# A change to a kernel

A Trainium2 kernel in raw Bass. Each change is traced through the code before it is run; then its result is given, and at the end why.

## The inputs

The reference program's inputs, by name, type and shape:

~~~text
x: float32 [6250, 256]
src: int32 [206250]
dst: int32 [206250]
edge_attr_16: float32 [206250, 16]
edge_attr_4: float32 [206250, 4]
edge_weight: float32 [206250]
L0_gnn_W_self: float32 [256, 256]
L0_gnn_W_neighbor: float32 [256, 256]
L0_gnn_bias: float32 [256]
L1_gnn_W_up0: float32 [64, 64]
L1_gnn_W_up1: float32 [64, 64]
L1_gnn_M1: float32 [16, 64]
L1_gnn_M2: float32 [64, 64]
L1_gnn_M3: float32 [64, 64]
L1_gnn_M4: float32 [64, 256]
L1_gnn_W_lin0: float32 [64, 64]
L1_gnn_W_lin1: float32 [64, 64]
L1_gnn_Wsc0: float32 [64, 64]
L1_gnn_Wsc1: float32 [64, 64]
L1_gnn_Wc0: float32 [64, 5]
L1_gnn_Wc1: float32 [64, 4]
L1_gnn_WB0: float32 [64, 64]
L1_gnn_WB1: float32 [64, 64]
L1_gnn_gamma0: float32 [64]
L1_gnn_beta0: float32 [64]
L1_gnn_gamma1: float32 [64]
~~~

## The kernel

This version passes the check below. Parts that the changes do not touch are left out, as marked.

~~~python
from contextlib import ExitStack
import concourse.bass as bass
from concourse import mybir
F32 = mybir.dt.float32
I32 = mybir.dt.int32
ALU = mybir.AluOpType
ACT = mybir.ActivationFunctionType
AX_X = mybir.AxisListType.X
ds = bass.ds
P = 128
N = 6250
E = 206250
D = 256
C = 64
R = 16
EPS = 1e-5
G = 4
# ... lines 18 to 26 left out
T = 50
NPAD = T * P
LAST = N - (T - 2) * P
NCH = 5
TC = T // NCH
H = T // 2
HN = H * P
NT = T - 1
BN = 320
assert T == NCH * TC and TC % 2 == 0 and 0 < LAST < P and NT < ROUNDS - 1
assert NU % 2 == 0 and SROWS * 4 == NSC and SC // 2 < ETAIL < SC
def bc(ap, axis, n):
    ap = ap.unsqueeze(axis)
    shape = list(ap.shape)
    shape[axis] = n
    return ap.to_broadcast(shape)
def build(nc, x, src, dst, attr16, attr4, weight, w_self, w_nb, bias, w_up0, w_up1, m1, m2, m3, m4,
# ... lines 44 to 46 left out
    x2_tab = nc.dram_tensor("x2_tab", [NPAD, D], F32).ap()
# ... lines 48 to 70 left out
    def rows(tab, t, n):
        return tab[ds(t * P, n * P), :].rearrange("(t p) d -> p t d", p=P)
    with ExitStack() as ctx:
        def sb(name, shape, dt=F32):
            return ctx.enter_context(nc.sbuf_tensor(name, shape, dt))
        def sem(name):
            return ctx.enter_context(nc.semaphore(name))
        acc = sb("acc", [P, 4, NPAD])
# ... lines 79 to 81 left out
        ones = sb("ones", [P, P])
# ... lines 83 to 95 left out
        gb_sb = sb("gb_sb", [P, 3, C])
# ... lines 97 to 105 left out
        eps_sb = sb("eps_sb", [P, 1])
        small = sb("small", [P, 32])
        ps = ctx.enter_context(nc.psum_tensor("ps", [P, 8, 512], F32))
        X = acc[:, 2:4, :].rearrange("p q n -> p (q n)").rearrange("p (t d) -> p t d", d=D)
# ... lines 110 to 167 left out
        with nc.Block() as block:
            @block.sync
            def _(sp):
# ... lines 171 to 189 left out
                for c in range(NCH):
                    sp.wait_ge(s_h, (c + 1) * TC)
                    sp.dma_start(rows(h_tab, c * TC, TC), h_st[:, c * TC:(c + 1) * TC, :]).then_inc(s_hst, 16)
                    if c == 0:
                        sp.wait_ge(s_fill, 16 * 5)
                        for tab, of in tails:
                            if len(tab.shape) == 1:
                                sp.dma_start(tab[0:ETAIL].unsqueeze(0), of[E0:E].unsqueeze(0)).then_inc(s_tail, 16)
                            else:
                                sp.dma_start(tab[0:ETAIL, :], of[E0:E, :]).then_inc(s_tail, 16)
                sp.wait_ge(s_hst, 16 * NCH)
                sp.wait_ge(s_tail, 16 * 5)
            @block.gpsimd
            def _(pool):
                nc.gpsimd.iota(win_i, pattern=[[1, WU]], base=0, channel_multiplier=0).then_inc(s_id, 1)
                nc.gpsimd.memset(ident[:, :], 0.0).then_inc(s_id, 1)
                nc.gpsimd.memset(ones[:, :], 1.0).then_inc(s_id, 1)
                pool.wait_ge(s_id, 3)
                nc.gpsimd.affine_select(out=ident[:, :], in_=ident[:, :], compare_op=ALU.not_equal, fill=1.0, base=0,
                                        pattern=[[-1, P]], channel_multiplier=1).then_inc(s_id, 1)
                nc.gpsimd.tensor_copy(win[:, :], win_i).then_inc(s_id, 1)
                zeroed = (m4_sb, up_sb, sc_sb, lin_sb, wb_sb)
                for tile in zeroed:
                    nc.gpsimd.memset(tile[:], 0.0).then_inc(s_id, 1)
                pool.wait_ge(s_id, 5 + len(zeroed))
                for to, of in wts2:
                    pool.dma_start(to, of).then_inc(s_wts2, 16)
                nc.gpsimd.memset(acc[:, 0:2, :], 0.0).then_inc(s_acc0, 1)
                pool.wait_ge(s_wts2, 16 * len(wts2))
            @block.scalar
            def _(act):
                act.wait_ge(s_zw, 1)
                for tab, of in tails:
                    flat = tab if len(tab.shape) == 1 else tab.rearrange("e f -> (e f)")
                    n = 1 if len(tab.shape) == 1 else tab.shape[1]
                    fill = neg if tab is dst_tail else cst[:, 0:8].bitcast(I32) if tab is src_tail else cst[:, 0:8 * n]
                    act.dma_start(flat.rearrange("(p f) -> p f", p=P), fill).then_inc(s_fill, 16)
                for to, of in wts:
                    act.dma_start(to, of).then_inc(s_wts, 16)
                for c in range(NCH):
                    t0 = c * TC
                    act.wait_ge(s_ln, c + 1)
                    nc.scalar.activation(rstd[:, t0:t0 + TC], lnt[:, 5, :], ACT.Sqrt, bias=eps_sb[:, 0:1],
                                         scale=1.0 / D).then_inc(s_sq, 1)
                    act.wait_ge(s_nb, c + 1)
                    with act.Fori(0, 2) as i:
                        for m in range(TC // 2):
                            t = i * (TC // 2) + (t0 + m)
                            nc.scalar.activation(row(h_st[:, ds(t, 1), :]), row(X[:, ds(t, 1), :]), ACT.Relu,
                                                 bias=nbias[:, ds(t, 1)], scale=rstd[:, ds(t, 1)]).then_inc(s_h, 1)
                act.wait_ge(s_wts, 16 * len(wts))
            @block.vector
            def _(dve):
                count = [0]
                def step(ins):
                    count[0] += 1
                    ins.then_inc(s_v0, 1)
                    dve.wait_ge(s_v0, count[0])
# ... lines 248 to 254 left out
                for c in range(NCH):
                    t0 = c * TC
                    dve.wait_ge(s_xin[c], 16 * (1 + (c == NCH - 1 and c * TC < T - 2)))
                    with dve.Fori(0, 2) as i:
                        for m in range(TC // 2):
                            t = i * (TC // 2) + (t0 + m)
                            nc.vector.bn_stats(row(mv[:, ds(t, 1), :]), row(X[:, ds(t, 1), :])).then_inc(s_bn, 1)
                    dve.wait_ge(s_bn, t0 + TC)
# ... lines 263 to 272 left out
                nc.vector.tensor_reduce(high, chk_i, AX_X, ALU.max).then_inc(s_v0, 1)
                nc.vector.tensor_reduce(low, chk_i, AX_X, ALU.min).then_inc(s_v0, 1)
                count[0] += 3
                dve.wait_ge(s_v0, count[0])
# ... lines 277 to 286 left out
                nc.vector.tensor_tensor(high_u, high_u, low_u, ALU.add).then_inc(s_v0, 1)
                count[0] += 1
                step(nc.vector.tensor_tensor(bad, bad, low, ALU.add))
                nc.vector.tensor_reduce(small[0:SROWS, 21:22], bad, AX_X, ALU.add).then_inc(s_v0, 1)
                count[0] += 1
                step(nc.vector.tensor_reduce(small[0:SROWS, 20:21], high_u, AX_X, ALU.add))
                nc.vector.tensor_tensor(small[0:SROWS, 20:21], small[0:SROWS, 20:21], small[0:SROWS, 21:22], ALU.add).then_inc(s_chk, 1)
# ... lines 294 to 298 left out
                nc.vector.tensor_scalar(small[:, 24:26], small[:, 22:24], -1.0, 1.0, ALU.mult, ALU.add).then_inc(s_v0, 1)
# ... lines 300 to 305 left out
            def _(pe):
                pe.wait_ge(s_id, 5)
                pe.wait_ge(s_first, 1)
                nc.tensor.matmul(ps[:, 5, 0:NSC], ones[0:1, :], base_f[0:1, :], start=True, stop=True).then_inc(s_bps, 1)
                pe.wait_ge(s_chk, 1)
                nc.tensor.matmul(ps[:, 4, 0:2], ones[0:SROWS, :], small[0:SROWS, 20:22], start=True, stop=True).then_inc(s_cnt, 1)
# ... lines 312 to 329 left out
        def edge_syms(ph):
            return dict(
                idx=[sem(f"idx{ph}_{s}") for s in range(2)],
                edge=[sem(f"edge{ph}_{s}") for s in range(2)],
                rad=[sem(f"rad{ph}_{s}") for s in range(2)],
                rad_used=[sem(f"rad_used{ph}_{s}") for s in range(2)],
                got=[[sem(f"got{ph}_{s}{j}") for j in range(2)] for s in range(2)],
                rel=sem(f"rel{ph}"), eq=sem(f"eq{ph}"),
                hot=[sem(f"hot{ph}_{s}") for s in range(2)],
                summed=[[sem(f"summed{ph}_{s}{j}") for j in range(2)] for s in range(2)],
                added=[sem(f"added{ph}_{j}") for j in range(2)],
                base=sem(f"base{ph}"),
# ... lines 342 to 346 left out
        def load_units(sp, layer, S, edge_views, rad_of, rad_to, edge_used, load_tile=None):
# ... lines 348 to 400 left out
        def hot_steps(dve, S, u, use, s, layer):
            def step_rel():
                dve.wait_ge(S["edge"][s], use * 32 + 32)
                base = (bc(base_f[:, ds(u * 2, 1)], 2, G).to_broadcast([P, 2, G]), bc(base_f[:, ds(u * 2, 2)], 2, G))[layer]
                nc.vector.tensor_tensor(rel.rearrange("p (j g) -> p j g", j=2), dsti[:, s, :].rearrange("p (j g) -> p j g", j=2),
                                        base, ALU.subtract).then_inc(S["rel"], 1)
            def step_eq(gu):
# ... lines 408 to 411 left out
                nc.vector.tensor_tensor(to, bc(win[:, 0:w], 1, 8), bc(rel, 2, w), ALU.is_equal).then_inc(S["eq"], 1)
            def step_hot(gu):
                dve.wait_ge(S["eq"], gu + 1)
                if layer == 0:
                    dve.wait_ge(S["summed"][s][1], use)
                    nc.vector.tensor_tensor(hot_u[:, s, :, :], eq_u, bc(wgt[:, s, :], 2, WU), ALU.mult).then_inc(S["hot"][s], 1)
# ... lines 418 to 424 left out
        def set_base(dve, S, layer, pz):
            w = float((WU, W)[layer])
            nc.vector.tensor_scalar(base_f[:, :], base_f[:, :], w, None, ALU.add).then_inc(S["base"], 1)
            nc.vector.tensor_scalar(base_i[:, :], base_i[:, :], w, None, ALU.add).then_inc(S["base"], 1)
            dve.wait_ge(S["base"], pz * 2 + 4)
        def first_base(dve, S, layer):
            nc.vector.tensor_scalar(base_f[:, :], base0_f[:, :], small[:, 24 + layer:25 + layer], None, ALU.mult).then_inc(S["base"], 1)
            dve.wait_ge(S["base"], 1)
            nc.vector.tensor_copy(base_i[:, :], base_f[0:1, :]).then_inc(S["base"], 1)
            dve.wait_ge(S["base"], 2)
# ... lines 435 to 444 left out
        with nc.Block() as block:
            @block.sync
            def _(sp):
                def load_tile(k, pz):
                    sp.wait_ge(tile_x1, pz * NT + k)
                    if isinstance(k, int):
                        sp.dma_start(xt_in[0:LAST, :], x[k * P:N, :]).then_inc(tile_in, 16)
                    else:
                        sp.dma_start(xt_in, x[ds(k * P, P), :]).then_inc(tile_in, 16)
                    sp.dma_start(ht_in, h_tab[ds(k * P, P), :]).then_inc(tile_in, 16)
                load_units(sp, 0, S, ((dsti, dst_u), (wgt, w_u)), lambda u: unit_of(a16_u, u),
                           lambda s: attr[:, s, :].rearrange("p (j n) -> p j n", j=2), [S["hot"]], load_tile)
            @block.gpsimd
            def _(pool):
                gather_units(pool, 0, S, h_tab, S["summed"], 2)
            @block.vector
            def _(dve):
                first_base(dve, S, 0)
                with dve.Fori(0, passes(dve, 0)) as pz:
# ... lines 464 to 466 left out
                    def unit(k, s, last=False, tile=False):
# ... lines 468 to 475 left out
                        nc.vector.tensor_tensor(to, to, ps[:, 6 + s, 0:2 * WU].rearrange("p (h w) -> p h w", h=2),
                                                ALU.add).then_inc(S["added"][s], 1)
                        if tile:
                            done = pz * NT + k
                            if s == 0:
                                dve.wait_ge(tile_tp, done + 1)
                                dve.wait_ge(tile_self, done)
                                nc.vector.tensor_copy(hT, ps[:, 4, 0:D]).then_inc(tile_ht, 1)
                            else:
                                dve.wait_ge(tile_self, done + 1)
                                nc.vector.tensor_tensor(row(X[:, ds(k, 1), :]), xt_in, ps[:, 5, 0:D], ALU.add).then_inc(tile_x1, 1)
# ... lines 487 to 503 left out
            def _(pe):
# ... lines 505 to 519 left out
                def tile_part(k, s):
                    done = pz * NT + k
                    if s == 0:
                        pe.wait_ge(tile_in, done * 32 + 32)
                        pe.wait_ge(tile_ht, done)
# ... lines 525 to 527 left out
                    else:
                        pe.wait_ge(tile_ht, done + 1)
                        pe.wait_ge(tile_x1, done)
                        nc.tensor.matmul(ps[:, 5, 0:D], ones[0:1, :], bias_sb[:, :], start=True, stop=False)
                        for b in range(2):
                            mm = nc.tensor.matmul(ps[:, 5, 0:D], hT[:, b * P:(b + 1) * P], ws_sb[:, b, :], start=False, stop=(b == 1))
# ... lines 534 to 565 left out
            @block.scalar
            def _(act):
                with act.Fori(0, passes(act, 0)) as pz:
                    with act.Fori(0, ROUNDS) as k:
                        for s in range(2):
                            use = pz * ROUNDS + k
                            gu = pz * NU + k * 2 + s
                            act.wait_ge(z1_ready, gu + 1)
                            act.wait_ge(z2_ready, gu)
                            nc.scalar.activation(r1, ps[:, 1, :], ACT.Silu).then_inc(r1_ready, 1)
                            act.wait_ge(z2_ready, gu + 1)
                            act.wait_ge(z3_ready, gu)
                            nc.scalar.activation(r2, ps[:, 2, :], ACT.Silu).then_inc(r2_ready, 1)
                            act.wait_ge(z3_ready, gu + 1)
                            act.wait_ge(r3_stored[s], use * 16)
                            nc.scalar.activation(r3[:, s, :], ps[:, 3, :], ACT.Silu).then_inc(r3_ready, 1)
                            act.wait_ge(r3_ready, gu + 1)
                            act.dma_start(r3_tab[ds(k * 2 + s, 1), :, :].rearrange("o p n -> (o p) n"), r3[:, s, :]).then_inc(r3_stored[s], 16)
                    for s in range(2):
                        act.wait_ge(r3_stored[s], pz * (16 * ROUNDS) + 16 * ROUNDS)
        t_clr = sem("t_clr")
        t_agg = sem("t_agg")
        t_x2 = sem("t_x2")
        t_bn, t_v, t_ln, t_sq, t_nb = (sem(n) for n in ("t_bn", "t_v", "t_ln", "t_sq", "t_nb"))
        t_h = sem("t_h")
        t_tp = sem("t_tp")
        t_ht = sem("t_ht")
        t_up_ps = sem("t_up_ps")
# ... lines 594 to 599 stand in the diff
        def flat(ap):
            return ap.rearrange("p t d -> p (t d)")
        with nc.Block() as block:
            def store(sp, c):
                sp.wait_ge(t_ht, (c + 1) * PC)
                sp.dma_start(h2t_tab[:, c * TC * D:(c + 1) * TC * D],
                             h2t[:, c % 2].rearrange("p t d -> p (t d)")).then_inc(t_st[0][c % 2], 16)
                sp.wait_ge(t_up, (c + 1) * PC)
                sp.dma_start(rows(up_tab, c * TC, TC), ups[:, c % 2]).then_inc(t_st[1][c % 2], 16)
            @block.sync
            def _(sp):
                for c in range(NCH):
                    sp.wait_ge(t_x2, (c + 1) * PC)
                    sp.dma_start(rows(x2_tab, c * TC, TC), X[:, c * TC:(c + 1) * TC, :]).then_inc(t_x2st, 16)
                    if c >= 1:
                        store(sp, c - 1)
                store(sp, NCH - 1)
                sp.wait_ge(t_x2st, 16 * NCH)
# ... lines 618 to 623 stand in the diff
                    for n in range(PC):
                        pair = c * PC + n
                        if pair >= 2:
                            pe.wait_ge(t_x2, pair - 1)
                        for half in range(2):
                            for k in range(2):
                                mm = nc.tensor.matmul(ps[:, pair % 2, half * D:(half + 1) * D],
                                                      acc[:, k, ds((pair * 2 + half) * P, P)], wn_sb[:, k, :],
                                                      start=(k == 0), stop=(k == 1))
                        mm.then_inc(t_agg, 1)
                neighbors(0)
                for c in range(NCH):
                    if c + 1 < NCH:
                        neighbors(c + 1)
                    for n in range(PC + 1):
                        if n < PC:
                            pair = c * PC + n
                            pe.wait_ge(t_h, pair * 4 + 4)
# ... lines 642 to 657 left out
            @block.vector
            def _(dve):
                count = [0]
                def step(ins):
                    count[0] += 1
                    ins.then_inc(t_v, 1)
                    dve.wait_ge(t_v, count[0])
                nc.vector.memset(X[:, T - 1, :], 0.0).then_inc(t_clr, 1)
                nc.vector.memset(small[:, 0:1], 0.0).then_inc(t_clr, 1)
                dve.wait_ge(t_clr, 2)
                nc.vector.memset(small[0:LAST, 0:1], 1.0).then_inc(t_clr, 1)
                dve.wait_ge(t_clr, 3)
                nc.vector.tensor_scalar(X[:, T - 2, :], X[:, T - 2, :], small[:, 0:1], None, ALU.mult).then_inc(t_clr, 1)
                nc.vector.tensor_scalar(m4_sb[:, :, 2, :], m4_sb[:, :, 2, :], 3.0 ** -0.5, None, ALU.mult).then_inc(t_clr, 1)
                dve.wait_ge(t_clr, 5)
                def x2_of(c):
                    for n in range(PC + 1):
                        if n < PC:
                            pair = c * PC + n
                            dve.wait_ge(t_agg, pair + 1)
                            xt = flat(X[:, 2 * pair:2 * pair + 2, :])
                            nc.vector.tensor_tensor(xt, xt, ps[:, pair % 2, :], ALU.add).then_inc(t_x2, 1)
                        if n >= 1:
                            pair = c * PC + n - 1
                            dve.wait_ge(t_x2, pair + 1)
                            for t in (2 * pair, 2 * pair + 1):
                                nc.vector.bn_stats(mv[:, t, :], X[:, t, :]).then_inc(t_bn, 1)
                    dve.wait_ge(t_bn, (c + 1) * TC)
                    if c >= 1:
                        dve.wait_ge(t_nb, c)
                    ln_stats(c, step, t_ln)
# ... lines 689 to 695 left out
                for c in range(NCH + 1):
                    if c < NCH:
                        x2_of(c)
                        dve.wait_ge(t_sq, c + 1)
                        ln_scale(c, step, t_nb)
                    if c >= 1:
                        ups_of(c - 1)
            @block.scalar
            def _(act):
                def deviation(c):
                    act.wait_ge(t_ln, c + 1)
                    nc.scalar.activation(rstd[:, c * TC:(c + 1) * TC], lnt[:, 5, :], ACT.Sqrt, bias=eps_sb[:, 0:1],
                                         scale=1.0 / D).then_inc(t_sq, 1)
                deviation(0)
                for c in range(NCH):
                    t0 = c * TC
                    act.wait_ge(t_nb, c + 1)
                    if c >= 2:
                        act.wait_ge(t_tp, (c - 1) * PC)
                    for i in range(TC):
                        xt, ht = X[:, t0 + i, :], h2p[:, c % 2, i, :]
                        how = dict(bias=nbias[:, t0 + i:t0 + i + 1], scale=rstd[:, t0 + i:t0 + i + 1])
                        nc.scalar.activation(ht[:, 0:C], xt[:, 0:C], ACT.Relu, **how).then_inc(t_h, 1)
                        nc.scalar.activation(ht[:, C:D].rearrange("p (v c) -> p c v", v=3),
                                             xt[:, C:D].rearrange("p (c v) -> p c v", v=3), ACT.Relu, **how).then_inc(t_h, 1)
                    if c + 1 < NCH:
                        deviation(c + 1)
                    if c >= 2:
                        act.wait_ge(t_st[0][c % 2], 16 * (c // 2))
                        act.wait_ge(t_up_ps, (c - 1) * PC)
                    for n in range(PC):
                        pair = c * PC + n
# ... lines 728 to 734 stand in the diff
        scaled = [[sem(f"scaled{s}{j}") for j in range(2)] for s in range(2)]
        y_part = sem("y_part")
        y_ready = [sem(f"y_ready{j}") for j in range(2)]
        add_below = sem("add_below")
        with nc.Block() as block:
            @block.sync
            def _(sp):
                load_units(sp, 1, S3, ((dsti, dst_u), (sh, a4_u)),
                           lambda u: r3_tab[ds(u, 1), :, :].rearrange("o p n -> (o p) n"), lambda s: r3[:, s, :],
                           [S3["hot"], [scaled[s][1] for s in range(2)]])
            @block.gpsimd
            def _(pool):
                gather_units(pool, 1, S3, up_tab, prods, 3)
            @block.scalar
            def _(act):
                with act.Fori(0, passes(act, 1)) as pz:
                    act.wait_ge(S3["fresh"], pz)
                    with act.Fori(0, ROUNDS) as k:
                        for s in range(2):
                            for j in range(2):
                                use, gu = pz * ROUNDS + k, pz * NU + k * 2 + s
                                if j == 0:
                                    act.wait_ge(S3["edge"][s], use * 32 + 32)
                                act.wait_ge(S3["got"][s][j], k * (16 * G) + 16 * G)
                                act.wait_ge(y_ready[j], gu)
                                for g in range(G):
                                    q = j * G + g
                                    for v in range(3):
                                        a = 4 * q + v + 1
                                        last = nc.scalar.activation(x1s[:, j, v, g, :], rows_g[:, s, q, (v + 1) * C:(v + 2) * C],
                                                                    ACT.Copy, scale=sh[:, s, a:a + 1])
                                last.then_inc(scaled[s][j], 1)
                    act.sem_inc(S3["settled"], 1)
            @block.tensor
            def _(pe):
                def radial(s, j, use):
# ... lines 771 to 773 left out
                    for g in range(G):
                        n = 2 * j + g // 2
                        mm = nc.tensor.matmul(ps[:, 2 * j + g // 2, (g % 2) * D:(g % 2 + 1) * D], r3[:, s, n * P:(n + 1) * P],
# ... lines 777 to 792 left out
                with pe.Fori(0, passes(pe, 1)) as pz:
# ... lines 794 to 801 left out
                    for s in range(2):
                        for j in range(2):
                            use, gu = pz * ROUNDS + (ROUNDS - 1), pz * NU + (NU - 2 + s)
                            if (s, j) != (1, 1):
                                s1, j1 = (s, 1) if j == 0 else (1 - s, 0)
                                radial(s1, j1, use + (s if j else 0))
# ... lines 808 to 816 stand in the diff
                        t = ps[:, 2 * j:2 * j + 2, :].rearrange("p a (g b c) -> p (a g) b c", g=2, b=4)
                        up = rows_g[:, s, j * G:(j + 1) * G, :].rearrange("p g (b c) -> p g b c", b=4)
                        to = prod[:, j, :, :, :]
                        dve.wait_ge(scaled[s][j], use + 1)
                        dve.wait_ge(prods[(s + 1 - j) % 2][1 - j], use + (s if j == 0 else 1))
                        nc.vector.tensor_tensor(y, x1s[:, j, 0], x1s[:, j, 1], ALU.add).then_inc(y_part, 1)
# ... lines 823 to 825 left out
                        nc.vector.tensor_tensor(to[:, :, 0:6:5, :], t[:, :, 0:2, :], bc(up[:, :, 0, :], 2, 2), ALU.mult)
                        dve.wait_ge(y_part, gu * 2 + (j + 1))
                        nc.vector.tensor_tensor(y, y, x1s[:, j, 2], ALU.add).then_inc(y_ready[j], 1)
                        nc.vector.tensor_tensor(to[:, :, 1:4, :], bc(t[:, :, 3, :], 2, 3), up[:, :, 1:4, :], ALU.mult)
                        dve.wait_ge(y_ready[j], gu + 1)
                        nc.vector.tensor_tensor(to[:, :, 4, :], t[:, :, 2, :], y, ALU.mult).then_inc(prods[s][j], 1)
                    def add_window(u, use, gu, s, j):
                        b = dve.value_load(base_i[0:1, ds(u * 2 + j, 1)], min_val=0, max_val=N - 1)
# ... lines 834 to 836 left out
                        below, m0, both = acc[C:P, 0:3, ds(b, W)], acc[0:C, 1, ds(b, W)], acc[:, 0:3:2, ds(b, W)]
                        nc.vector.tensor_tensor(below, below, sums[C:P, 0:3, :], ALU.add).then_inc(add_below, 1)
                        nc.vector.tensor_tensor(m0, m0, sums[0:C, 3, :], ALU.add)
                        dve.wait_ge(add_below, gu * 2 + (j + 1))
                        nc.vector.tensor_tensor(both, both, sums[:, 4:6, :], ALU.add).then_inc(S3["added"][j], 1)
# ... lines 842 to 870 left out
        X2 = work[:, 0:T * D].rearrange("p (t d) -> p t d", d=D)
        spare = work[:, T * D:]
        el = [mlp, spare]
        a0 = [e[:, 0:BN] for e in el]
        sq = [e[:, BN:4 * BN].rearrange("p (v n) -> p v n", v=3) for e in el]
        hu = [e[:, 4 * BN:5 * BN] for e in el]
        hw = [e[:, 5 * BN:6 * BN] for e in el]
        hp = [e[:, 6 * BN:7 * BN] for e in el]
        h2s = mlp[:, 0:4 * D].rearrange("p (s h d) -> p s h d", s=2, h=2)
        osq = spare[:, 0:12 * C].rearrange("p (s h d) -> p s h d", s=2, h=2)
        tot = mlp[:, 4 * D:4 * D + 8 * C].rearrange("p (h d) -> p h d", h=2)
        par = mlp[:, 1536:1536 + 2 * C].rearrange("p (a c) -> p a c", a=2)
        mean = mlp[:, 1664:1664 + C]
        stat = mlp[:, 1728:1728 + 2 * C].rearrange("p (a c) -> p a c", a=2)
        scl = mlp[:, 1856:1856 + D].rearrange("p (q c) -> p q c", q=4)
        O = acc[:, :, HN:].rearrange("p q (t h c) -> p q t h c", t=H, h=2)
        O0 = acc[:, 0, HN:].rearrange("p (n c) -> p n c", c=C)
        xsq = acc[:, 1, 0:HN]
        NB = HN // BN
        TH = H // NCH
        u_x2 = sem("u_x2")
# ... lines 892 to 898 stand in the diff
        u_ad = [sem(f"u_ad{s}") for s in range(2)]
        u_z = sem("u_z")
        u_v = sem("u_v")
        u_par = sem("u_par")
        u_mean = sem("u_mean")
        u_xc = sem("u_xc")
        u_xsq = sem("u_xsq")
        u_var = sem("u_var")
# ... lines 907 to 912 stand in the diff
            @block.sync
            def _(sp):
                sp.dma_start(X2, rows(x2_tab, 0, T)).then_inc(u_x2, 16)
# ... lines 916 to 922 stand in the diff
                load(H - 1, H // 2, 0)
# ... lines 924 to 929 stand in the diff
                        if m > 0:
                            stores += 1
                            sp.dma_start(out[t * P:(t + m) * P, :].rearrange("(t p) d -> p t d", p=P), X2[:, t:t + m, :]).then_inc(u_out, 16)
                sp.dma_start(out[(T - 2) * P:N, :], X2[0:LAST, T - 2, :]).then_inc(u_out, 16)
                sp.wait_ge(u_out, 16 * stores)
            @block.gpsimd
            def _(pool):
                pool.wait_ge(u_x2, 16)
                nc.gpsimd.tensor_tensor(X2[:, :, 0:C], X2[:, :, 0:C], bc(gb_sb[:, 1, :], 1, T), ALU.add).then_inc(u_beta, 1)
            @block.tensor
            def _(pe):
# ... lines 941 to 954 stand in the diff
                    for q in range(4):
                        nc.tensor.matmul(o[:, :, q * C:(q + 1) * C], acc[:, q, ds(i * P, P)], wb_sb[:, min(q, 1), :],
                                         start=(q == 0), stop=False)
                    pe.wait_ge(u_h2[s], k * 16 + 16)
                    for h in range(2):
                        for b in range(2):
                            mm = nc.tensor.matmul(o[:, h, b * P:(b + 1) * P], h2s[:, s, h, b * P:(b + 1) * P], sc_sb[:, b, :],
                                                  start=False, stop=(h == 1 and b == 1))
                    mm.then_inc(u_o[s], 1)
                for k in range(H // 2):
                    for s in range(2):
                        pair(k * 2 + s, k, s)
                pair(H - 1, H // 2, 0)
# ... lines 968 to 987 stand in the diff
                    act.wait_ge(u_ad[s], k * 2)
                    nc.scalar.activation(osq[:, s, :, :], ps[:, s, :].rearrange("p (h d) -> p h d", h=2)[:, :, C:D],
                                         ACT.Square).then_inc(u_cp[s], 1)
                    nc.scalar.activation(O[:, :, ds(i, 1), :, :].rearrange("p q o h c -> p (q o) h c"), o, ACT.Copy).then_inc(u_cp[s], 1)
                with act.Fori(0, H // 2) as k:
# ... lines 993 to 1030 stand in the diff
                    dve.wait_ge(u_cp[s], k * 2 + 2)
                    dve.wait_ge(u_ad[1 - s], k * 2 + 2 * s)
                    nc.vector.tensor_tensor(tot[:, :, 0:C], tot[:, :, 0:C],
                                            O[:, 0, ds(i, 1), :, :].rearrange("p o h c -> p (o h) c"), ALU.add).then_inc(u_ad[s], 1)
                    nc.vector.tensor_tensor(tot[:, :, C:D], tot[:, :, C:D], osq[:, s, :, :], ALU.add).then_inc(u_ad[s], 1)
                with dve.Fori(0, H // 2) as k:
                    for s in range(2):
                        pair(k * 2 + s, k, s)
                pair(H - 1, H // 2, 0)
                dve.wait_ge(u_ad[0], 2 * (H // 2) + 2)
                dve.wait_ge(u_cp[0], 2 * (H // 2) + 2)
                dve.wait_ge(u_cp[1], 2 * (H // 2))
                count = [0]
                def step(ins):
                    count[0] += 1
                    ins.then_inc(u_v, 1)
                    dve.wait_ge(u_v, count[0])
# ... lines 1048 to 1080 stand in the diff
        ("w_lin0", "L1_gnn_W_lin0"), ("w_lin1", "L1_gnn_W_lin1"), ("w_sc0", "L1_gnn_Wsc0"), ("w_sc1", "L1_gnn_Wsc1"),
        ("wc0", "L1_gnn_Wc0"), ("wc1", "L1_gnn_Wc1"), ("w_b0", "L1_gnn_WB0"), ("w_b1", "L1_gnn_WB1"),
        ("gamma0", "L1_gnn_gamma0"), ("beta0", "L1_gnn_beta0"), ("gamma1", "L1_gnn_gamma1"))
def kernel(**inputs):
# ... lines 1085 to 1093 left out
    args["out"] = nc.dram_tensor("out_0", (N, D), F32, kind="ExternalOutput").ap()
# ... lines 1095 to 1097 left out
~~~

## The check

Each version is built for the chip and then run in the instruction-level simulator with its race detector on. The run must end, and the outputs must be finite and agree with the reference within bounds. A version can fail by a data race, a semaphore race, a deadlock, NaN or inf, wrong values, a read of memory that it has not written, or a refusal by the build. The simulator fills memory that was never written with NaN and refuses most reads of bytes that still belong to an earlier tile.

## Change 1, to the kernel above

~~~diff
--- before.py
+++ after.py
@@ -594,6 +594,7 @@
         t_up = sem("t_up")
         t_st = [[sem(f"t_st{i}{s}") for s in range(2)] for i in range(2)]
         t_x2st = sem("t_x2st")
+        s_clear = sem("s_clear")
         stage = work[:, :].rearrange("p (a s t d) -> p a s t d", a=3, s=2, t=TC)
         h2p, h2t, ups = stage[:, 0], stage[:, 1], stage[:, 2]
         PC = TC // 2
@@ -618,6 +619,15 @@
                 for i in range(2):
                     for s in range(2):
                         sp.wait_ge(t_st[i][s], 16 * ((NCH + 1 - s) // 2))
+            @block.gpsimd
+            def _(pool):
+                half = -(-(T // 2) // TC)
+                pool.wait_ge(t_nb, half)
+                pool.wait_ge(t_h, 2 * TC * half)
+                pool.wait_ge(t_x2st, 16 * half)
+                nc.gpsimd.memset(acc[:, 2, :], 0.0).then_inc(s_clear, 1)
+                pool.wait_ge(t_agg, T // 2)
+                nc.gpsimd.memset(acc[:, 0:2, :], 0.0).then_inc(s_clear, 1)
             @block.tensor
             def _(pe):
                 def neighbors(c):
@@ -728,7 +738,6 @@
                         act.wait_ge(t_tp, pair + 1)
                         nc.scalar.activation(flat(h2t[:, c % 2, 2 * n:2 * n + 2, :]), ps[:, 2 + pair % 2, :], ACT.Copy).then_inc(t_ht, 1)
         S3 = edge_syms(3)
-        s_clear = sem("s_clear")
         t_ready = [[sem(f"t_ready{s}{j}") for j in range(2)] for s in range(2)]
         S3["rad_used"] = [t_ready[s][1] for s in range(2)]
         prods = [[sem(f"prods{s}{j}") for j in range(2)] for s in range(2)]
@@ -808,9 +817,7 @@
                             sums(s, j, use, gu)
             @block.vector
             def _(dve):
-                nc.vector.memset(acc[:, 0:3, :], 0.0).then_inc(s_clear, 1)
                 first_base(dve, S3, 1)
-                dve.wait_ge(s_clear, 1)
                 with dve.Fori(0, passes(dve, 1)) as pz:
                     dve.wait_ge(S3["fresh"], pz)
                     def products(s, j, k, use, gu):
@@ -892,7 +899,7 @@
         u_beta = sem("u_beta")
         u_lin = [sem(f"u_lin{s}") for s in range(2)]
         u_in = [sem(f"u_in{s}") for s in range(2)]
-        u_el = sem("u_el")
+        u_el = [sem(f"u_el{s}") for s in range(2)]
         u_h2 = [sem(f"u_h2{s}") for s in range(2)]
         u_o = [sem(f"u_o{s}") for s in range(2)]
         u_cp = [sem(f"u_cp{s}") for s in range(2)]
@@ -907,6 +914,7 @@
         u_st = sem("u_st")
         u_rt = sem("u_rt")
         u_fin = sem("u_fin")
+        u_fin1 = sem("u_fin1")
         u_out = sem("u_out")
         h2v = h2t_tab.rearrange("p (h t d) -> p h t d", h=2, d=D)
         with nc.Block() as block:
@@ -916,7 +924,8 @@
                 def load(i, k, s):
                     sp.wait_ge(u_o[s], k)
                     sp.dma_start(h2s[:, s, :, :], h2v[:, :, ds(i, 1), :].rearrange("p h o d -> p (h o) d")).then_inc(u_h2[s], 16)
-                sp.wait_ge(u_el, 9 * NB)
+                for s in range(2):
+                    sp.wait_ge(u_el[s], 9 * NB // 2)
                 with sp.Fori(0, H // 2) as k:
                     for s in range(2):
                         load(k * 2 + s, k, s)
@@ -924,6 +933,7 @@
                 stores = 1
                 for n in range(NCH):
                     for h in range(2):
+                        sp.wait_ge(u_fin1, 2 * n + h + 1)
                         sp.wait_ge(u_fin, 2 * n + h + 1)
                         t = h * H + n * TH
                         m = min(TH, T - 2 - t)
@@ -941,14 +951,15 @@
                 with pe.Fori(0, NB // 2) as k:
                     for s in range(2):
                         n = (k * 2 + s) * BN
-                        pe.wait_ge(u_el, k * 18)
+                        pe.wait_ge(u_el[s], k * 9)
                         for q, parts in enumerate((((0, 0), (1, 0)), ((0, 1),), ((1, 1), (2, 2)), ((2, 1),))):
                             for h in range(2):
                                 for b, wl in parts:
                                     mm = nc.tensor.matmul(ps[:, 4 * s + q, 0:BN], lin_sb[:, wl, h, :], acc[:, b, ds(n + h * HN, BN)],
                                                           start=(h == 0 and (b, wl) == parts[0]), stop=(h == 1 and (b, wl) == parts[-1]))
                         mm.then_inc(u_lin[s], 1)
-                pe.wait_ge(u_el, 9 * NB)
+                for s in range(2):
+                    pe.wait_ge(u_el[s], 9 * NB // 2)
                 def pair(i, k, s):
                     o = ps[:, s, :].rearrange("p (h d) -> p h d", h=2)
                     pe.wait_ge(u_cp[s], k * 2)
@@ -968,20 +979,23 @@
                 pe.wait_ge(u_par, 1)
                 nc.tensor.matmul(ps[:, 4, 0:C], ones[:, :], par[:, 0, :], start=True, stop=True).then_inc(u_mean, 1)
                 pe.wait_ge(u_par, 2)
-                nc.tensor.matmul(ps[:, 5, 0:2 * C], ones[:, :], par.rearrange("p a c -> p (a c)"), start=True, stop=True).then_inc(u_var, 1)
+                nc.tensor.matmul(ps[:, 5, 0:C], ones[:, :], par[:, 1, :], start=True, stop=True).then_inc(u_var, 1)
+                pe.wait_ge(u_par, 3)
+                nc.tensor.matmul(ps[:, 6, 0:C], ones[:, :], par[:, 0, :], start=True, stop=True).then_inc(u_var, 1)
             @block.scalar
             def _(act):
                 with act.Fori(0, NB // 2) as k:
                     for s in range(2):
                         act.wait_ge(u_lin[s], k + 1)
-                        act.wait_ge(u_el, k * 18)
+                        act.wait_ge(u_el[s], k * 9)
                         b = 4 * s
                         for to, col in ((hu[s], (3, 1)), (hp[s], (7, 6)), (hw[s], (4, 2))):
                             nc.scalar.activation(to, ps[:, b, 0:BN], ACT.Identity, scale=wc_sb[:, col[0]:col[0] + 1],
                                                  bias=wc_sb[:, col[1]:col[1] + 1]).then_inc(u_in[s], 1)
                         nc.scalar.activation(a0[s], ps[:, b, 0:BN], ACT.Copy).then_inc(u_in[s], 1)
                         nc.scalar.activation(sq[s], ps[:, b + 1:b + 4, 0:BN], ACT.Square).then_inc(u_in[s], 1)
-                act.wait_ge(u_el, 9 * NB)
+                for s in range(2):
+                    act.wait_ge(u_el[s], 9 * NB // 2)
                 def pair(i, k, s):
                     o = ps[:, s, :].rearrange("p (h q c) -> p q h c", h=2, q=4)
                     act.wait_ge(u_o[s], k + 1)
@@ -993,38 +1007,41 @@
                     for s in range(2):
                         pair(k * 2 + s, k, s)
                 pair(H - 1, H // 2, 0)
+                act.wait_ge(u_st, 1)
+                nc.scalar.activation(stat[:, 1, :], stat[:, 1, :], ACT.Sqrt, bias=eps_sb[:, 0:1]).then_inc(u_rt, 1)
                 act.wait_ge(u_xc, 1)
                 nc.scalar.activation(xsq, acc[:, 0, HN:], ACT.Square).then_inc(u_xsq, 1)
-                act.wait_ge(u_st, 1)
-                nc.scalar.activation(stat, stat, ACT.Sqrt, bias=eps_sb[:, 0:1]).then_inc(u_rt, 1)
+                act.wait_ge(u_st, 2)
+                nc.scalar.activation(stat[:, 0, :], stat[:, 0, :], ACT.Sqrt, bias=eps_sb[:, 0:1]).then_inc(u_rt, 1)
             @block.vector
             def _(dve):
                 with dve.Fori(0, NB // 2) as k:
                     for s in range(2):
-                        b, base = 4 * s, k * 18 + 9 * s
+                        b = 4 * s
                         L = ds((k * 2 + s) * BN, BN)
                         def after(m):
-                            dve.wait_ge(u_el, base + m)
+                            dve.wait_ge(u_el[s], k * 9 + m)
                         dve.wait_ge(u_in[s], k * 5 + 5)
                         vv, gq = sq[s][:, 0, :], sq[s][:, 1, :]
-                        nc.vector.tensor_tensor(vv, vv, sq[s][:, 1, :], ALU.add).then_inc(u_el, 1)
-                        nc.vector.tensor_tensor(hu[s], hu[s], a0[s], ALU.mult).then_inc(u_el, 1)
-                        nc.vector.tensor_tensor(hp[s], hp[s], a0[s], ALU.mult).then_inc(u_el, 1)
+                        nc.vector.tensor_tensor(vv, vv, sq[s][:, 1, :], ALU.add).then_inc(u_el[s], 1)
+                        nc.vector.tensor_tensor(hu[s], hu[s], a0[s], ALU.mult).then_inc(u_el[s], 1)
+                        nc.vector.tensor_tensor(hp[s], hp[s], a0[s], ALU.mult).then_inc(u_el[s], 1)
                         after(1)
-                        nc.vector.tensor_tensor(vv, vv, sq[s][:, 2, :], ALU.add).then_inc(u_el, 1)
+                        nc.vector.tensor_tensor(vv, vv, sq[s][:, 2, :], ALU.add).then_inc(u_el[s], 1)
                         after(2)
                         nc.vector.scalar_tensor_tensor(out=hu[s], in0=hu[s], scalar=wc_sb[:, 0:1], in1=a0[s],
-                                                       op0=ALU.add, op1=ALU.mult).then_inc(u_el, 1)
+                                                       op0=ALU.add, op1=ALU.mult).then_inc(u_el[s], 1)
                         after(4)
-                        nc.vector.tensor_tensor(hw[s], hw[s], vv, ALU.mult).then_inc(u_el, 1)
+                        nc.vector.tensor_tensor(hw[s], hw[s], vv, ALU.mult).then_inc(u_el[s], 1)
                         nc.vector.scalar_tensor_tensor(out=gq, in0=vv, scalar=wc_sb[:, 8:9], in1=hp[s],
-                                                       op0=ALU.mult, op1=ALU.add).then_inc(u_el, 1)
+                                                       op0=ALU.mult, op1=ALU.add).then_inc(u_el[s], 1)
                         after(6)
-                        nc.vector.tensor_tensor(acc[:, 0, L], hu[s], hw[s], ALU.add).then_inc(u_el, 1)
+                        nc.vector.tensor_tensor(acc[:, 0, L], hu[s], hw[s], ALU.add).then_inc(u_el[s], 1)
                         after(7)
                         nc.vector.scalar_tensor_tensor(out=acc[:, 1:4, L], in0=bc(gq, 1, 3), scalar=wc_sb[:, 5:6],
-                                                       in1=ps[:, b + 1:b + 4, 0:BN], op0=ALU.add, op1=ALU.mult).then_inc(u_el, 1)
-                dve.wait_ge(u_el, 9 * NB)
+                                                       in1=ps[:, b + 1:b + 4, 0:BN], op0=ALU.add, op1=ALU.mult).then_inc(u_el[s], 1)
+                for s in range(2):
+                    dve.wait_ge(u_el[s], 9 * NB // 2)
                 nc.vector.memset(tot[:, :, :], 0.0).then_inc(u_z, 1)
                 dve.wait_ge(u_z, 1)
                 def pair(i, k, s):
@@ -1048,33 +1065,52 @@
                 nc.vector.tensor_tensor(par[:, 0, :], tot[:, 0, 0:C], tot[:, 1, 0:C], ALU.add).then_inc(u_par, 1)
                 step(nc.vector.tensor_tensor(tot[:, 0, C:D], tot[:, 0, C:D], tot[:, 1, C:D], ALU.add))
                 step(nc.vector.tensor_reduce(par[:, 1, :], tot[:, 0, C:D].rearrange("p (v c) -> p c v", v=3), AX_X, ALU.add))
+                dve.wait_ge(u_par, 2)
                 dve.wait_ge(u_mean, 1)
-                step(nc.vector.tensor_scalar(mean, ps[:, 4, 0:C], 1.0 / N, None, ALU.mult))
+                nc.vector.tensor_scalar(mean, ps[:, 4, 0:C], 1.0 / N, None, ALU.mult).then_inc(u_v, 1)
+                count[0] += 1
+                dve.wait_ge(u_var, 1)
+                nc.vector.tensor_scalar(stat[:, 1, :], ps[:, 5, 0:C], 1.0 / (3 * N), None, ALU.mult).then_inc(u_st, 1)
+                dve.wait_ge(u_v, count[0])
                 step(nc.vector.tensor_tensor(O0, O0, bc(mean, 1, T), ALU.subtract))
                 step(nc.vector.memset(O[:, 0, H - 1, 1, :], 0.0))
-                step(nc.vector.memset(small[:, 0:1], 0.0))
-                step(nc.vector.memset(small[0:LAST, 0:1], 1.0))
                 nc.vector.tensor_scalar(O[:, 0, H - 2, 1, :], O[:, 0, H - 2, 1, :], small[:, 0:1], None, ALU.mult).then_inc(u_xc, 1)
+                dve.wait_ge(u_rt, 1)
+                step(nc.vector.reciprocal(stat[:, 1, :], stat[:, 1, :]))
+                step(nc.vector.tensor_tensor(scl[:, 1, :], stat[:, 1, :], gb_sb[:, 2, :], ALU.mult))
+                groups = [(n, h) for n in range(NCH) for h in range(2)]
+                def parts(n, h, q):
+                    o = O[:, q:q + 1 + 2 * q, TH * n:TH * n + TH, h, :]
+                    xt = X2[:, h * H + TH * n:h * H + TH * n + TH, :]
+                    if q == 0:
+                        return o, xt[:, :, 0:C].unsqueeze(1)
+                    return o, xt[:, :, C:D].rearrange("p t (c v) -> p v t c", v=3)
+                def add_part(some, q, done):
+                    for m in range(len(some) + 1):
+                        if m < len(some):
+                            o, _ = parts(*some[m], q)
+                            nc.vector.tensor_tensor(o, o, bc(bc(scl[:, q, :], 1, TH), 1, 1 + 2 * q), ALU.mult).then_inc(u_v, 1)
+                            count[0] += 1
+                        if m >= 1:
+                            o, xt = parts(*some[m - 1], q)
+                            dve.wait_ge(u_v, count[0] - (m < len(some)))
+                            nc.vector.tensor_tensor(xt, xt, o, ALU.add).then_inc(done, 1)
+                dve.wait_ge(u_x2, 16)
+                dve.wait_ge(u_beta, 1)
+                add_part(groups[0:2], 1, u_fin1)
                 dve.wait_ge(u_xsq, 1)
                 nc.vector.tensor_reduce(par[:, 0, :], xsq.rearrange("p (n c) -> p c n", c=C), AX_X, ALU.add).then_inc(u_par, 1)
-                dve.wait_ge(u_var, 1)
-                step(nc.vector.tensor_scalar(stat[:, 0, :], ps[:, 5, 0:C], 1.0 / N, None, ALU.mult))
-                nc.vector.tensor_scalar(stat[:, 1, :], ps[:, 5, C:2 * C], 1.0 / (3 * N), None, ALU.mult).then_inc(u_st, 1)
-                dve.wait_ge(u_rt, 1)
-                step(nc.vector.reciprocal(stat, stat))
+                add_part(groups[2:3], 1, u_fin1)
+                dve.wait_ge(u_var, 2)
+                nc.vector.tensor_scalar(stat[:, 0, :], ps[:, 6, 0:C], 1.0 / N, None, ALU.mult).then_inc(u_st, 1)
+                add_part(groups[3:4], 1, u_fin1)
+                dve.wait_ge(u_rt, 2)
+                step(nc.vector.reciprocal(stat[:, 0, :], stat[:, 0, :]))
                 step(nc.vector.tensor_tensor(scl[:, 0, :], stat[:, 0, :], gb_sb[:, 0, :], ALU.mult))
-                step(nc.vector.tensor_tensor(scl[:, 1, :], stat[:, 1, :], gb_sb[:, 2, :], ALU.mult))
-                step(nc.vector.tensor_copy(scl[:, 2:4, :], bc(scl[:, 1, :], 1, 2)))
-                dve.wait_ge(u_beta, 1)
-                for n in range(NCH):
-                    for h in range(2):
-                        o = O[:, :, TH * n:TH * n + TH, h, :]
-                        xt = X2[:, h * H + TH * n:h * H + TH * n + TH, :]
-                        step(nc.vector.tensor_tensor(o, o, bc(scl, 2, TH), ALU.mult))
-                        nc.vector.tensor_tensor(xt[:, :, 0:C], xt[:, :, 0:C], o[:, 0, :, :], ALU.add).then_inc(u_v, 1)
-                        count[0] += 1
-                        xv = xt[:, :, C:D].rearrange("p t (c v) -> p v t c", v=3)
-                        nc.vector.tensor_tensor(xv, xv, o[:, 1:4, :, :], ALU.add).then_inc(u_fin, 1)
+                add_part(groups[0:4], 0, u_fin)
+                for group in groups[4:]:
+                    add_part([group], 1, u_fin1)
+                    add_part([group], 0, u_fin)
 _INS = (("x", "x"), ("src", "src"), ("dst", "dst"), ("attr16", "edge_attr_16"), ("attr4", "edge_attr_4"), ("weight", "edge_weight"),
         ("w_self", "L0_gnn_W_self"), ("w_nb", "L0_gnn_W_neighbor"), ("bias", "L0_gnn_bias"), ("w_up0", "L1_gnn_W_up0"),
         ("w_up1", "L1_gnn_W_up1"), ("m1", "L1_gnn_M1"), ("m2", "L1_gnn_M2"), ("m3", "L1_gnn_M3"), ("m4", "L1_gnn_M4"),
~~~

### Trace

Step 1. The hunks in order.
- `s_clear` moves to before the third block.
- A new gpsimd body there waits on `t_nb`, `t_h`, `t_x2st` and `t_agg`, then clears `acc[:, 2, :]` and `acc[:, 0:2, :]`.
- The vector memset of `acc[:, 0:3, :]` and its wait leave the layer-1 block.
- `u_el` becomes a pair indexed by `s`; its waits on SP, PE, ACT and DVE are rescaled.
- `u_fin1` is new, and SP waits on it before each output store.
- PE splits the variance matmul: bank 5 from `par[:, 1, :]` after `u_par` 2, bank 6 from `par[:, 0, :]` after `u_par` 3.
- ACT takes two Sqrt passes, on `stat[:, 1, :]` and then `stat[:, 0, :]`.
- The DVE tail is reordered: a new `dve.wait_ge(u_par, 2)`, the helpers `parts` and `add_part`, and no memsets of `small[:, 0:1]`.

Step 2. The early clear of quarter 2. NPAD = 6400 and D = 256, so `acc[:, 2, :]` holds 6400/256 = 25 tiles of X, numbers 0 to 24. Here `half = -(-(T // 2) // TC)` = ceil(25/10) = 3, so the waits cover chunks 0 to 2, tiles 0 to 29. `t_nb` at 3 is raised in `ln_scale(c, step, t_nb)`, which follows `x2_of(c)`, and that waits for `t_bn` at 30. All `bn_stats` reads of these tiles are finished by then. `t_h` at 2*10*3 = 60 is two ACT activations per tile over 30 tiles. The next activation gives 61, and ScalarE is a strict FIFO, so the 60 are the first 60. The compute readers are covered.

Step 3. Does `pool.wait_ge(t_x2st, 16 * half)`, which is 48, prove that stores 0, 1 and 2 have read their data? SP issues five stores on that one semaphore. Between stores 2 and 3 it runs `store(sp, 1)`, which waits for `t_ht` and `t_up` at 10. Neither waits for store 2 to finish, and store 3 needs only `t_x2` at 20. Stores 2 and 3 can therefore be in flight together. The Trainium skill (DMA page) warns that two in-flight DMAs on one semaphore can let a wait pass with one of them incomplete, and that DMAs from one issuer do not complete in FIFO order. The passing code waits only for the total, 80. This is a possible semaphore race. Whether the detector counts two DMAs of one queue as ordered is not shown, so the finding is possible rather than certain.

Step 4. Quarters 0 and 1. `mm.then_inc(t_agg, 1)` comes once per pair after its last matmul, and there are 25 pairs. `pool.wait_ge(t_agg, T // 2)` waits for 25, so every `acc[:, k, ...]` read as stationary or moving data is finished. A memset of SBUF is legal on gpsimd. In the next block `first_base` no longer stands beside a wait on `s_clear`. The first `add_window` of layer 1 is in a later `nc.Block`, and the kernel already carries other data across blocks with no explicit wait. The removed wait leaves no counter hanging, since no printed line waits on `s_clear` any more.

Step 5. `u_el`. NB = 25*128/320 = 10, so each `s` runs 5 trips of 9 increments, 45 in all; `9 * NB // 2` = 45. In a trip, three increments come before `after(1)`, the fourth before `after(2)`, the fifth before `after(4)`, the seventh before `after(6)`, the eighth before `after(7)`, and the ninth ends it. Trip k = 0 waits for 0 on PE and ACT, k = 2 for 18, k = 4 for 36. PE's wait for `k * 9` on slot s frees banks 4s to 4s+3, and the other slot uses the other four banks. The counts agree. `after(7)` does need the seventh, `gq`: a VectorE queue is a FIFO, and the count of 7 is the `gq` instruction.

Step 6. `u_par` in the tail, with increments in program order.
- `nc.vector.tensor_tensor(par[:, 0, :], ...).then_inc(u_par, 1)` gives 1.
- `step(nc.vector.tensor_tensor(tot[:, 0, C:D], ...))` raises `u_v`, since `step` does `ins.then_inc(u_v, 1)`.
- `step(nc.vector.tensor_reduce(par[:, 1, :], ...))` also raises `u_v` only.
- `dve.wait_ge(u_par, 2)` is next.

Who brings `u_par` to 2? The only other increment is `nc.vector.tensor_reduce(par[:, 0, :], xsq...).then_inc(u_par, 1)`, on this same DVE queue after `add_part(groups[0:2], 1, u_fin1)`. It stands behind the wait.

Step 7. Could another engine supply it? In this block PE raises `u_lin`, `u_o`, `u_mean` and `u_var`. ACT raises `u_in`, `u_cp`, `u_rt` and `u_xsq`, gpsimd raises `u_beta`, and SP raises its DMA semaphores. None raises `u_par`. Hunk lines 1048 to 1080 stand whole in the diff, and every other line of this block is printed or in a hunk. The semaphore is created just before the block, so an earlier block cannot raise it. DVE stops with `u_par` = 1.

Step 8. The others then stop too. PE runs the `u_mean` matmul on `u_par` 1 and then waits for 2. ACT waits for `u_st` 1, which DVE raises only after `u_var` 1, which needs PE past `u_par` 2. SP waits for `u_fin1` 1. This circle is independent of timing. In the unchanged code, 2 was the count of the `xsq` reduction; the new waits treat 2 as the end of `par[:, 1, :]` and 3 as the end of `xsq`, so the count is one short.

Step 9. The remaining places, briefly. `parts` with q = 1 takes `q:q + 1 + 2 * q`, quarters 1 to 3, and with q = 0 quarter 0 only. The broadcast of `scl[:, q, :]` becomes [P, 3, TH, C] or [P, 1, TH, C], and the shapes match. `add_part` waits `count[0] - (m < len(some))`, so each add follows its own multiply. Each group gives one `u_fin` and one `u_fin1`, ten in all, and SP waits for at most 10. `small[:, 0:1]` is set by the third block's `memset(small[0:LAST, 0:1], 1.0)`; apart from column 0, the printed later uses of `small` take column 25. Sqrt with `eps_sb` on SBUF is legal.

Step 10. Weighing. The `t_x2st` wait of step 3 is a possible semaphore race in an earlier block, and rests on how the detector treats DMAs of one queue. The missing `u_par` increment stops DVE, PE, ACT and SP on every schedule, and no unseen line can raise it. The certain one ranks first. The forecast is that the run will not end: DVE is expected to stand at `dve.wait_ge(u_par, 2)`, with a semaphore-race report at `t_x2st` as the lesser possibility.

Verdict before the run: it deadlocks (chance of passing: 2 in 100).

### Result

The version failed with a semaphore race.

~~~text
SemaphoreRace: SP (I-2426) increments semaphore 183:t_x2st from 48 to 64 and is not ordered after Pool (I-2451)'s wait for it >= 48, which can be met by SP (I-2412) (incremented it to 16), SP (I-2414) (incremented it to 32), SP (I-2420) (incremented it to 48) and also by SP (I-2414) (incremented it to 32), SP (I-2420) (incremented it to 48) and this update: on hardware the wait may pass after either.
~~~

## Trying a fix

Step 3 found it: SP's fourth `t_x2st` increment, 48 to 64, may precede the three that Pool's wait for 48 counts. SP must order it after them, keeping the early clear. The patch also mends step 6's missing `u_par` increment and makes Pool await its own clears.

~~~diff
--- before.py
+++ after.py
@@ -612,4 +612,6 @@
                 for c in range(NCH):
                     sp.wait_ge(t_x2, (c + 1) * PC)
+                    if c == -(-(T // 2) // TC):
+                        sp.wait_ge(t_x2st, 16 * c)
                     sp.dma_start(rows(x2_tab, c * TC, TC), X[:, c * TC:(c + 1) * TC, :]).then_inc(t_x2st, 16)
                     if c >= 1:
@@ -629,4 +631,5 @@
                 pool.wait_ge(t_agg, T // 2)
                 nc.gpsimd.memset(acc[:, 0:2, :], 0.0).then_inc(s_clear, 1)
+                pool.wait_ge(s_clear, 2)
             @block.tensor
             def _(pe):
@@ -1065,5 +1068,5 @@
                 nc.vector.tensor_tensor(par[:, 0, :], tot[:, 0, 0:C], tot[:, 1, 0:C], ALU.add).then_inc(u_par, 1)
                 step(nc.vector.tensor_tensor(tot[:, 0, C:D], tot[:, 0, C:D], tot[:, 1, C:D], ALU.add))
-                step(nc.vector.tensor_reduce(par[:, 1, :], tot[:, 0, C:D].rearrange("p (v c) -> p c v", v=3), AX_X, ALU.add))
+                nc.vector.tensor_reduce(par[:, 1, :], tot[:, 0, C:D].rearrange("p (v c) -> p c v", v=3), AX_X, ALU.add).then_inc(u_par, 1)
                 dve.wait_ge(u_par, 2)
                 dve.wait_ge(u_mean, 1)
~~~

SP waits for 48 before store 3, so the increments to 64 and 80 follow every one that Pool counts; the first three stores need nothing from Pool, so no circle arises. The reduction now takes `u_par` to 2 and the `xsq` reduction to 3, as PE expects. `s_clear` reaches exactly 2. The remaining risk is an unseen use of column 0 of `small`, or a race in the reordered tail; neither shows in print. Chance of passing: 85 in 100.

The patched version passed the check.

The version with all three edits passed, so the race report is gone and the run ends; it was not run on a chip. The SP wait cures the race and keeps the early clear. It gives up the overlap of store 3, and of SP's later work, with stores 0 to 2. The stall at `u_par` was never seen in a run, and no run tested that edit alone, so whether it is needed is not proven by a run.

## Why change 1 failed

The deciding rule is that an increment which a wait does not count, and which could help meet it in place of a counted one, is safe only when it is ordered after that wait, or after the increments that the wait counts. The Trainium skill's DMA page gives the reason on hardware: DMAs from one issuer need not complete in FIFO order. The memset of `acc[:, 2, :]` could then zero tiles 0 to 24 while a store still reads them, so a chip is exposed too (not run). Before the change the wait was for the total, 80, which no subset meets.

The trace in hindsight. Step 3 found the real cause with the right numbers, then left it open: "Whether the detector counts two DMAs of one queue as ordered is not shown". Step 10 ranked it second to the stall at `dve.wait_ge(u_par, 2)`, although it placed the race in an earlier block. What was missed is that the check asks whether a wait can be met by different increments, which needs no unlucky timing. The DMA page, already cited there, settles the order for the chip; that the detector also takes the stores as unordered is shown by the message.

Steps 6 to 8 hold by the code: nothing printed that can run before that wait brings `u_par` to 2, and the patched version adds exactly that increment. The stall itself was not seen in a run.

To carry over. When a change adds a wait for part of a semaphore's total, check whether each increment that the wait does not count is ordered after the wait or after the counted increments; if one is ordered after neither and could help meet the wait in place of a counted one, treat it as a certain semaphore race and rank it by its place in the program. Issue order alone does not give that order between DMAs.
